# A change to a kernel

A Trainium2 kernel in raw Bass. Each change is traced through the code before it is run; then its result is given, and at the end why.

## The inputs

From the reference program:

~~~python
kernel_name = 'mk_recurrent_d2_jaxref_r8_03f8a8'
~~~

The reference program's inputs, by name, type and shape:

~~~text
L0_attn_x: float32 [8, 512, 128]
L0_attn_Wz: float32 [128, 128]
L0_attn_bz: float32 [128]
L0_attn_Wx: float32 [128, 128]
L0_attn_bx: float32 [128]
L0_attn_WB: float32 [128, 16]
L0_attn_bB: float32 [16]
L0_attn_WC: float32 [128, 16]
L0_attn_bC: float32 [16]
L0_attn_Wdt: float32 [128, 128]
L0_attn_bdt: float32 [128]
L0_attn_A_log: float32 [128, 16]
L0_attn_Wout: float32 [128, 128]
L0_attn_bout: float32 [128]
L0_ffn_router_w: float32 [8, 128]
L0_ffn_w1_w: float32 [8, 512, 128]
L0_ffn_w1_b: float32 [8, 512]
L0_ffn_w2_w: float32 [8, 128, 512]
L0_ffn_w2_b: float32 [8, 128]
L0_ffn_wg_w: float32 [8, 512, 128]
L0_ffn_wg_b: float32 [8, 512]
L1_attn_WQ: float32 [128, 128]
L1_attn_WK: float32 [128, 128]
L1_attn_WV: float32 [128, 128]
L1_ffn_w_ln1: float32 [128]
L1_ffn_Wq: float32 [128, 1024]
L1_ffn_Wkva: float32 [128, 48]
L1_ffn_Wkvb: float32 [16, 512]
L1_ffn_Wo: float32 [1024, 128]
L1_ffn_w_ln2: float32 [128]
L1_ffn_Wgate: float32 [128, 8]
L1_ffn_expert_bias: float32 [8]
L1_ffn_Wg: float32 [8, 128, 64]
L1_ffn_Wu: float32 [8, 128, 64]
L1_ffn_Wd: float32 [8, 64, 128]
L1_ffn_sWg: float32 [1, 128, 64]
L1_ffn_sWu: float32 [1, 128, 64]
L1_ffn_sWd: float32 [1, 64, 128]
~~~

## The kernel

This version passes the check below. Parts that the changes do not touch are left out, as marked.

~~~python
from contextlib import ExitStack
import numpy as np
import concourse.bass as bass
from concourse import mybir
ALU = mybir.AluOpType
ACT = mybir.ActivationFunctionType
AX = mybir.AxisListType.X
F32 = mybir.dt.float32
BF16 = mybir.dt.bfloat16
F32R = mybir.dt.float32r
U32 = mybir.dt.uint32
P = 128
B, L = 8, 512
J = L // P
NS = 16
E, FF = 8, 512
FT = FF // P
# ... lines 18 to 21 left out
MT = E * I1 // P
# ... lines 23 to 38 left out
    ("before", [P, P]), ("ones", [P, P]), ("steps", [P, T]), ("tiles", [P, NT]),
# ... lines 40 to 46 left out
LAYER0_ONLY = {"before", "ones", "steps", "tiles", "router0"}
# ... lines 48 to 54 left out
def two_layers(nc, x, w, out, xs, ys):
    with ExitStack() as ctx:
        def sb(name, shape, dt=F32):
            return ctx.enter_context(nc.sbuf_tensor(name, shape, dt))
        def sems(names, scope=ctx):
            return [scope.enter_context(nc.semaphore(n)) for n in names.split()]
# ... lines 61 to 67 left out
        bank = [ctx.enter_context(nc.psum_tensor(f"bank{i}", [P, 2, L], F32)) for i in range(4)]
        def bk(i):
            return bank[i // 2][:, i % 2, :]
# ... lines 71 to 83 left out
        scan = scan_tiles(nc, ctx)
        gate2 = sb("gate2", [P, 2, T])
        slot2 = sb("slot2", [P, 2, T], U32)
        bias_cols = nc.dram_tensor("bias_cols", (E, P, 2 * FT), F32, kind="Internal").ap()
# ... lines 88 to 92 left out
        expert_of = only0.enter_context(nc.sbuf_tensor("expert_of", [P, NT], U32))
        token_of = only0.enter_context(nc.sbuf_tensor("token_of", [P, NT], U32))
        bias16 = only0.enter_context(nc.sbuf_tensor("bias16", [3, E * P], BF16))
        bcol = only0.enter_context(nc.sbuf_tensor("bcol", [P, E * XB // P], F32))
        w2 = only0.enter_context(nc.sbuf_tensor("w2", [P, E * FF], F32))
        ones16 = only0.enter_context(nc.sbuf_tensor("ones16", [3, P], BF16))
        xn_t_all = only0.enter_context(nc.sbuf_tensor("xn_t_all", [P, B * L], F32))
# ... lines 100 to 109 left out
        with ExitStack() as own:
# ... lines 111 to 117 left out
            with nc.Block() as block:
                @block.sync
                def _(sp):
# ... lines 121 to 126 left out
                    sp.dma_start(b2[:, :], biases.rearrange("(e k) -> e k", e=E)[:, 2 * FF:].rearrange("e (k c) -> e k c", c=E)).then_inc(setup_in, 16)
                    sp.wait_ge(setup_bias, 5)
                    for part in range(3):
                        sp.dma_start(bias16[part:part + 1, :], bias_part[:, part, :]).then_inc(setup_rows, 16)
                    sp.wait_ge(setup_done, 1)
                    sp.dma_start(bias_cols.rearrange("e p c -> p e c"),
                                 bcol[:, :].rearrange("p (e k) -> p e k", e=E)[:, :, 0:2 * FT]).then_inc(setup_rows, 16)
# ... lines 134 to 151 left out
                    nc.vector.tensor_copy(ident16[:], c["ident"][:])
# ... lines 153 to 189 left out
                def _(pe):
# ... lines 191 to 199 left out
                    nc.tensor.transpose(bk(4)[:, 0:E * XB // P], bias_rows[:, :], c["ident"][0:E * XB // P, 0:E * XB // P]).then_inc(setup_mm, 1)
# ... lines 201 to 219 left out
def scan_tiles(nc, ctx):
    def sb(name, shape, dt=F32):
        return ctx.enter_context(nc.sbuf_tensor("sc_" + name, shape, dt))
# ... lines 223 to 229 left out
class Scan:
# ... lines 231 to 233 left out
    def project(self, what, to, xn_t):
        s, c = self.s, self.c
        weight, rows, sem = {"dt": (c["wdt"][:], P, "sc_dtp"), "bc": (c["wbc"][:, 0:2 * NS], 2 * NS, "sc_bcp"),
                             "x": (c["wx"][:], P, "sc_xp"), "z": (c["wz"][:], P, "sc_zp")}[what]
        self.nc.tensor.matmul(to[0:rows, :], weight, xn_t, start=True, stop=True).then_inc(s[sem], 1)
    def project_out(self, pe, b, to):
        pe.wait_ge(self.s["sc_yz"], b + 1)
        for j in range(J):
            last = self.nc.tensor.matmul(to[:, j * P:(j + 1) * P], self.v["y"][:, 0, j * P:(j + 1) * P], self.c["wout"][:],
                                         start=True, stop=True)
        last.then_inc(self.s["sc_outp"], 1)
    def store_bc(self, sp, b):
        sp.wait_ge(self.s["sc_bc"], b + 1)
        sp.dma_start(self.bc_d[b], self.v["bc32"][:, :]).then_inc(self.s["sc_bc_out"], 16)
    def load_rows(self, eng, b, k, what):
        n = b * NC + k
        if k == 0:
            eng.wait_ge(self.s["sc_bc_out"], 16 * (b + 1))
        if n >= 2:
            eng.wait_ge(self.s["sc_ub" if what == 0 else "sc_hc"], n - 1)
        first = NS * what + PER * k
        eng.dma_start(self.v["bc_wide"][:, n % 2, what, :, :],
                      self.bc_d[b, first:first + PER, :].partition_broadcast(P)).then_inc(self.rows_in[what][n % 2], 16)
    def take_bc(self, act, b, at):
        act.wait_ge(self.s["sc_bcp"], b + 1)
        if b >= 1:
            act.wait_ge(self.s["sc_bc_out"], 16 * b)
        self.nc.scalar.activation(self.v["bc32"][:], at[0:2 * NS, :], ACT.Identity,
                                  bias=self.c["bbc"][0:2 * NS, :]).then_inc(self.s["sc_bc"], 1)
    def take_dt(self, act, b, at):
        af, v, s, c = self.nc.scalar.activation, self.v, self.s, self.c
        act.wait_ge(s["sc_dtp"], b + 1)
        if b >= 1:
            act.wait_ge(s["sc_dt"], b)
        af(v["log_dt"][:], at, ACT.Abs, bias=c["bdt"][:])
        af(v["relu_dt"][:], at, ACT.Relu, bias=c["bdt"][:]).then_inc(s["sc_dtr"], 1)
        act.wait_ge(s["sc_dtr"], b + 1)
        af(v["log_dt"][:], v["log_dt"][:], ACT.Exp, scale=-1.0).then_inc(s["sc_exp"], 1)
    def logarithm(self, act, b):
        act.wait_ge(self.s["sc_exp"], b + 1)
        self.nc.scalar.activation(self.v["log_dt"][:], self.v["log_dt"][:], ACT.Ln, bias=1.0).then_inc(self.s["sc_parts"], 1)
    def take_z(self, act, b, at):
        act.wait_ge(self.s["sc_zp"], b + 1)
        if b >= 1:
            act.wait_ge(self.s["sc_yz"], b)
        self.nc.scalar.activation(self.v["z"][:], at, ACT.Tanh, bias=self.half_bz[:], scale=0.5).then_inc(self.s["sc_z"], 1)
# ... lines 280 to 290 left out
    def make_dt(self, dve, b):
# ... lines 292 to 295 left out
        self.nc.vector.tensor_tensor(v["dt"][:], v["relu_dt"][:], v["log_dt"][:], ALU.add).then_inc(s["sc_dt"], 1)
    def make_u(self, dve, b, at):
        s, v = self.s, self.v
        dve.wait_ge(s["sc_xp"], b + 1)
        dve.wait_ge(s["sc_dt"], b + 1)
        self.nc.vector.scalar_tensor_tensor(v["u"][:], at, self.c["bx"][:], v["dt"][:], ALU.add, ALU.mult).then_inc(s["sc_u"], 1)
    def enter(self, dve, b, k):
        n, s, v = b * NC + k, self.s, self.v
        if k == 0:
            dve.wait_ge(s["sc_u"], b + 1)
# ... lines 306 to 314 left out
    def step(self, dve, b, k):
# ... lines 316 to 318 left out
        self.nc.vector.tensor_tensor_scan(merged(v["state"][:]), merged(v["a"][:, n % 2, :, :]), merged(v["ub"][:]), 0.0,
                                          ALU.mult, ALU.add).then_inc(s["sc_scan"], 1)
# ... lines 321 to 328 left out
    def add(self, dve, b, k):
# ... lines 330 to 333 left out
        self.nc.vector.tensor_tensor(v["y"][:], v["y"][:], v["ub"][:], ALU.add).then_inc(s["sc_add"], 1)
    def gate(self, dve, b):
        s, v = self.s, self.v
        dve.wait_ge(s["sc_add"], (NC - 1) * (b + 1))
        self.nc.vector.tensor_tensor(v["y"][:, 1, :], v["y"][:, 0, :], v["y"][:, 1, :], ALU.add).then_inc(s["sc_sum"], 1)
        dve.wait_ge(s["sc_sum"], b + 1)
        dve.wait_ge(s["sc_z"], b + 1)
        self.nc.vector.scalar_tensor_tensor(v["y"][:, 0, :], v["z"][:], 1.0, v["y"][:, 1, :], ALU.add, ALU.mult).then_inc(s["sc_yz"], 1)
    def finish(self, dve, b, at):
        dve.wait_ge(self.s["sc_outp"], b + 1)
        self.nc.vector.scalar_tensor_tensor(self.v["rows"][:, b % 3, :, :], at.rearrange("p (j d) -> p j d", j=J), 0.5,
                                            self.c["bout"][:].unsqueeze(1).to_broadcast([P, J, P]),
                                            ALU.mult, ALU.add).then_inc(self.s["sc_rows"], 1)
def route(nc, sems_of_stage, bk, c, x, xs, t):
    xn_t_all, eps = t["xn_t_all"], t["eps"]
    PARTS = 4
    taken = []
    with ExitStack() as own:
        def sb(name, shape, dt=F32):
            return own.enter_context(nc.sbuf_tensor(name, shape, dt))
# ... lines 354 to 382 left out
        scan = t["scan_of"]
        x_v = x.rearrange("b (j p) d -> b p j d", p=P)
        with nc.Block() as block:
            @block.sync
            def _(sp):
# ... lines 388 to 395 left out
                sp.dma_start(t["w2"][:, :].rearrange("p (e f) -> p e f", e=E),
                             t["w"]["wexp"].rearrange("p (e f) -> p e f", e=E)[:, :, 2 * FF:]).then_inc(t["late_in"], 16)
# ... lines 398 to 406 left out
                for low in (0, 64):
                    for table, name, half in ((t["cos_q"], "cos", even), (t["sin_q"], "sin", odd)):
                        rows = t["w"][name][half, :].unsqueeze(1).to_broadcast([16, 4, L])
# ... lines 410 to 415 left out
                for b in range(SCANNED, B):
                    sp.wait_ge(s["xnt_ready"], b + 1)
                    sp.dma_start(t["xnt_d"][b], xn_t_all[:, b * L:(b + 1) * L]).then_inc(t["late_in"], 16)
# ... lines 419 to 423 left out
            def _(pe):
                mm = nc.tensor.matmul
                mm(bk(5)[:, 0:P], c["ones"][:], c["before"][:], start=True, stop=True)
                mm(bk(5)[:, P:P + 1], c["before"][:], c["ones"][:, 0:1], start=True, stop=True).then_inc(s["counted_psum"], 1)
                for b in range(B + 1):
                    if b < B:
# ... lines 430 to 432 left out
                        for j in range(J):
                            last = nc.tensor.transpose(bk(b % 4)[:, j * P:(j + 1) * P], rows_all[:, b * J + j, :], c["ident"][:])
                        last.then_inc(s["xnt_psum"], 1)
                    if b >= 1:
                        pe.wait_ge(s["xnt_ready"], b)
                        for i in range(J * (b - 1), J * b):
                            last = mm(bk(4)[:, i * E:(i + 1) * E], xn_t_all[:, i * P:(i + 1) * P], c["router0"][:],
                                      start=True, stop=True)
                last.then_inc(s["logits_ready"], 1)
                scan.project("dt", bk(6), xn_t_all[:, 0:L])
                scan.project("bc", bk(7), xn_t_all[:, 0:L])
                pe.wait_ge(s["picked_ready"], 1)
                pe.wait_ge(s["lane_ready"], 1)
                mm(bk(5)[:, 0:T * E], c["before"][:], picked[:].rearrange("p a b -> p (a b)"), start=True, stop=True)
                mm(bk(0)[:, 0:T * E], c["ones"][:], picked[:].rearrange("p a b -> p (a b)"), start=True,
                   stop=True).then_inc(s["counts_psum"], 1)
                pe.wait_ge(scan.s["sc_dtr"], 1)
                scan.project("x", bk(6), xn_t_all[:, 0:L])
                pe.wait_ge(scan.s["sc_bc"], 1)
                scan.project("z", bk(7), xn_t_all[:, 0:L])
                for i in range(T):
# ... lines 454 to 456 left out
                    for k in range(2):
                        last = mm(bk(3)[:, 0:2 * NT], at_place[:, i, k, :], named[:, i, k, :, :].rearrange("p a m -> p (a m)"),
# ... lines 459 to 461 left out
            def _(act):
                af = nc.scalar.activation
                act.wait_ge(s["counted_psum"], 1)
                af(counted[:], bk(5)[:, 0:P], ACT.Copy).then_inc(s["counted_ready"], 1)
                af(lane[:], bk(5)[:, P:P + 1], ACT.Copy).then_inc(s["lane_ready"], 1)
                for b in range(B + 1):
                    if b < B:
                        act.wait_ge(s["var_ready"], b + 1)
                        af(std[:, b * J:(b + 1) * J], mv[:, b * J:(b + 1) * J, 1], ACT.Sqrt, bias=eps[:]).then_inc(s["std_ready"], 1)
                    if b >= 1:
                        act.wait_ge(s["xnt_psum"], b)
                        af(xn_t_all[:, (b - 1) * L:b * L], bk((b - 1) % 4), ACT.Copy).then_inc(s["xnt_ready"], 1)
                act.wait_ge(s["shifted"], 1)
                af(prob[:], prob[:], ACT.Exp).then_inc(s["exp_ready"], 1)
                scan.take_bc(act, 0, bk(7))
                scan.take_dt(act, 0, bk(6))
                scan.logarithm(act, 0)
                scan.take_z(act, 0, bk(7))
                act.wait_ge(s["lane_ready"], 1)
                for part in range(PARTS):
                    lo, hi = part * T // PARTS, (part + 1) * T // PARTS
                    act.wait_ge(s["tile_ready"], part + 1)
                    for i in range(lo, hi):
                        af(named[:, i, :, 0, :], at_tile[:, i, :, :], ACT.Copy, scale=float(i))
                    af(named[:, lo:hi, :, 1, :], at_tile[:, lo:hi, :, :], ACT.Copy, scale=lane[:]).then_inc(s["named_ready"], 1)
            @block.vector
            def _(dve):
# ... lines 489 to 511 left out
                for k in range(2):
                    link(v.scalar_tensor_tensor(chosen[:], rank[:], float(k), prob[:], ALU.is_equal, ALU.mult))
                    link(v.tensor_reduce(t["gate2"][:, k, 0:T].unsqueeze(2), chosen[:], AX, ALU.add))
# ... lines 515 to 518 left out
                for e in range(E):
                    last = v.tensor_tensor_scan(slot[:].rearrange("p i e -> p (i e)")[:, e * T:(e + 1) * T], c["ones"][:, 0:T],
                                                upto[:, e, :], 0.0, ALU.mult, ALU.add)
# ... lines 522 to 527 left out
                link(v.tensor_reduce(n_tiles[:].unsqueeze(2), over, AX, ALU.add))
                link(v.tensor_tensor_scan(first[:], c["ones"][:, 0:E], n_tiles[:], 0.0, ALU.mult, ALU.add))
                link(v.tensor_tensor(first[:], first[:], n_tiles[:], ALU.subtract))
                link(v.scalar_tensor_tensor(upto[:], first[:].unsqueeze(2).to_broadcast([P, E, T]), float(P), upto[:],
                                            ALU.mult, ALU.add))
                link(v.tensor_tensor(slot[:], bk(5)[:, 0:T * E].rearrange("p (i e) -> p i e", e=E),
                                     upto[:].rearrange("p e i -> p i e"), ALU.add))
                for k in range(2):
                    link(v.scalar_tensor_tensor(chosen[:], rank[:], float(k), slot[:], ALU.is_equal, ALU.mult))
                    link(v.tensor_reduce(slot_f[:, k, :].unsqueeze(2), chosen[:], AX, ALU.add))
# ... lines 538 to 543 left out
                for part in range(PARTS):
                    lo, hi = part * T // PARTS, (part + 1) * T // PARTS
# ... lines 546 to 548 left out
                                    ALU.is_equal).then_inc(s["tile_ready"], 1)
                    shape = [P, hi - lo, 2, P]
                    v.tensor_tensor(at_place[:, lo:hi, :, :], counted[:].unsqueeze(1).unsqueeze(1).to_broadcast(shape),
                                    place[:, :, lo:hi].rearrange("p k i -> p i k").unsqueeze(3).to_broadcast(shape),
                                    ALU.is_equal).then_inc(s["place_ready"], 1)
                for h in range(0, NT, 32):
                    n = min(32, NT - h)
                    reached = cmp_a[:].rearrange("p a b c -> p (a b) c")[:, 0:n, :]
                    link(v.tensor_tensor(reached, c["tiles"][:, h:h + n].unsqueeze(2).to_broadcast([P, n, E]),
                                         first[:].unsqueeze(1).to_broadcast([P, n, E]), ALU.is_ge))
                    link(v.tensor_reduce(expert_f[:, h:h + n].unsqueeze(2), reached, AX, ALU.add))
                link(v.tensor_scalar(expert_f[:], expert_f[:], -1.0, None, ALU.add))
                link(v.tensor_copy(t["expert_of"][:], expert_f[:]))
                link(v.memset(t["scan"]["a"][:, :, :, 0:1], 0.0))
                scan.make_dt(dve, 0)
                scan.make_u(dve, 0, bk(6))
                dve.wait_ge(s["tokens_psum"], 1)
                link(v.tensor_copy(token_f[:], bk(3)[:, NT:2 * NT]))
                link(v.scalar_tensor_tensor(token_f[:], bk(3)[:, 0:NT], float(P), token_f[:], ALU.mult, ALU.add))
                link(v.tensor_copy(t["token_of"][:], token_f[:]))
        nc.all_engine_barrier(sems_to_clear=span(taken))
SCAN_TILE, TILES_A_CHUNK = -3, 3
def experts0(nc, sems_of_stage, bk, c, xs, ys, t):
    w2, bias16, ones16, expert_of, wexp, bias_cols = t["w2"], t["bias16"], t["ones16"], t["expert_of"], t["w"]["wexp"], t["bias_cols"]
    xn_t_all, scan = t["xn_t_all"], t["scan_of"]
    taken = []
# ... lines 575 to 589 stand in the diff
        w_in = sems_of_stage(" ".join(f"w_in{k}" for k in range(WB)), own, taken)
        def chunk_due(m):
            n, rest = divmod(m - SCAN_TILE, TILES_A_CHUNK)
            return (n // NC, n % NC) if rest == 0 and 0 <= n < SCANNED * NC else None
        def scan_due(m):
            at = chunk_due(m)
            return at[0] if at is not None and at[1] == 0 else None
        with nc.Block() as block:
            @block.sync
            def _(sp):
                def stage(m):
                    if m >= WB:
                        sp.wait_ge(s["hid_ready"], m - WB + 1)
                    e = sp.value_load(expert_of[0:1, m:m + 1], min_val=0, max_val=E - 1)
                    sp.dma_start(wst[:, m % WB, 0:2 * FF], wexp[:, bass.ds(e * XW, 2 * FF)]).then_inc(w_in[m % WB], 16)
                    sp.dma_start(wst[:, m % WB, 2 * FF:], bias_cols[bass.ds(e, 1)].rearrange("o p c -> (o p) c")).then_inc(w_in[m % WB], 16)
                def put(k):
                    sp.wait_ge(s["yrow_ready"], (k + 1) * part)
                    rows = ys[k * (part * P):(k + 1) * (part * P)]
# ... lines 609 to 617 stand in the diff
            @block.tensor
            def _(pe):
                mm = nc.tensor.matmul
                def turn_rows(m):
                    pe.wait_ge(tokens_in[m % FETCHED], 16 * (m // FETCHED + 1))
                    if m >= 1:
# ... lines 624 to 637 stand in the diff
                    e = pe.value_load(expert_of[0:1, m:m + 1], min_val=0, max_val=E - 1)
                    pe.wait_ge(s["hid_ready"], m + 1)
                    if m >= 1:
# ... lines 641 to 647 stand in the diff
                turn_rows(1)
# ... lines 649 to 674 stand in the diff
                def take_rows(m):
                    act.wait_ge(s["xcol_psum"], m + 1)
                    if m >= 3:
                        act.wait_ge(s["up_psum"], m - 2)
                    af(xcol[:, m % 3, :], bk(4)[:, 0:P], ACT.Copy).then_inc(s["xcol_ready"], 1)
                def take_outputs(m):
                    act.wait_ge(s["down_psum"], m + 1)
                    af(yrow[:, m, :], bk(5)[:, 0:P], ACT.Copy).then_inc(s["yrow_ready"], 1)
                scan.decay(act, 0, 0)
                scan.decay(act, 0, 1)
                take_rows(0)
                take_rows(1)
                for m in range(NT + 2):
                    if m >= NT:
# ... lines 689 to 711 stand in the diff
            @block.gpsimd
            def _(pool):
                for m in range(NT):
                    if m >= FETCHED:
                        pool.wait_ge(s["xcol_psum"], m - FETCHED + 1)
# ... lines 717 to 726 stand in the diff
                for m in range(NT, NT + 8):
                    for what, after in ((0, 6), (1, 8)):
                        if (at := chunk_due(m - after)) is not None:
                            scan.load_rows(pool, *at, what)
            @block.vector
            def _(dve):
                v = nc.vector
                for m in range(SCAN_TILE, NT + 2):
# ... lines 735 to 746 stand in the diff
                        if at[1] == NC - 1:
                            scan.gate(dve, at[0])
                    if (at := chunk_due(m)) is not None:
                        scan.enter(dve, *at)
                    if (at := chunk_due(m - 1)) is not None:
# ... lines 752 to 764 stand in the diff
    n = prob.shape[1]
    def over(col):
        return small[:, :, col:col + 1].to_broadcast([P, n, E])
    link(v.tensor_reduce(small[:, :, 0:1], prob[:], AX, ALU.max))
    v.tensor_tensor(prob[:], prob[:], over(0), ALU.subtract).then_inc(s["shifted"], 1)
    dve.wait_ge(s["exp_ready"], turn + 1)
    link(v.tensor_reduce(small[:, :, 1:2], prob[:], AX, ALU.add))
    link(v.reciprocal(small[:, :, 2:3], small[:, :, 1:2]))
    link(v.tensor_tensor(prob[:], prob[:], over(2), ALU.mult))
    other = prob[:].unsqueeze(2).to_broadcast([P, n, E, E])
    mine = prob[:].unsqueeze(3).to_broadcast([P, n, E, E])
    v.tensor_tensor(cmp_a[:], other, mine, ALU.is_gt)
    link(v.tensor_tensor(cmp_b[:], other, mine, ALU.is_equal))
    lower = c["lower"][:].rearrange("p (a b) -> p a b", a=E).unsqueeze(1).to_broadcast([P, n, E, E])
    link(v.tensor_tensor(cmp_b[:], cmp_b[:], lower, ALU.mult))
    link(v.tensor_tensor(cmp_a[:], cmp_a[:], cmp_b[:], ALU.add))
    link(v.tensor_reduce(rank[:].unsqueeze(3), cmp_a[:], AX, ALU.add))
    if not normalise:
        v.scalar_tensor_tensor(gates[:], rank[:], 1.5, prob[:], ALU.is_lt, ALU.mult).then_inc(s["gates_ready"], 1)
        return
    link(v.scalar_tensor_tensor(gates[:], rank[:], 1.5, prob[:], ALU.is_lt, ALU.mult))
    link(v.tensor_reduce(small[:, :, 3:4], gates[:], AX, ALU.add))
    link(v.reciprocal(small[:, :, 2:3], small[:, :, 3:4]))
    v.tensor_tensor(gates[:], gates[:], over(2), ALU.mult).then_inc(s["gates_ready"], 1)
SLOTS = 24
WHEN = dict(
# ... lines 791 to 794 left out
    turn_gates=41, gate_hidden=44, down=46, final=47, result=48)
SCANNED, SCAN_START, SCAN_STRIDE = 3, -14, 4
SCAN_PIECES = {
    10: dict(fetch=(-16, None), bc=(-14, 6), store=(-13, None), dt=(-8, 5), log=(-7, None), make_dt=(-4, None), x=(-3, 7),
             z=(10, 5), gate=(32, None), out=(34, 7)),
    18: dict(fetch=(-21, None), bc=(-15, 6), store=(-14, None), dt=(-15, 5), log=(-14, None), make_dt=(-4, None), x=(-1, 7),
             z=(2, 5), gate=(32, None), out=(33, 7)),
    2: dict(fetch=(-28, None), bc=(-23, 6), store=(-22, None), dt=(-6, 5), log=(-5, None), make_dt=(-4, None), x=(-1, 6),
# ... lines 803 to 809 left out
def layer1(nc, sems_of_stage, bk, bank, c, x, ys, out, t):
    vaug, wvo, scan, cos_k, sin_k, cos_q, sin_q = (t[k] for k in "vaug wvo scan_of cos_k sin_k cos_q sin_q".split())
# ... lines 812 to 814 left out
    with ExitStack() as own:
        def sb(name, shape, dt=F32):
            return own.enter_context(nc.sbuf_tensor(name, shape, dt))
# ... lines 818 to 831 left out
        turned = sb("turned", [P, 2, L])
        cmp_a, cmp_b = (turned[:, i, 0:J * E * E].rearrange("p (j a b) -> p j a b", j=J, a=E) for i in range(2))
# ... lines 834 to 870 left out
        def scan_start(b):
            return SCAN_START + SCAN_STRIDE * NC * (b - SCANNED)
        def scan_due(slot, what):
            for b in range(SCANNED, B):
                after, bank_of = SCAN_PIECES[scan_start(b) % SLOTS][what]
                if slot == scan_start(b) + after:
                    return b, bank_of
        def chunk_due(slot, after):
            n, rest = divmod(slot - after - SCAN_START, SCAN_STRIDE)
            return (SCANNED + n // NC, n % NC) if rest == 0 and 0 <= n < (B - SCANNED) * NC else None
# ... lines 881 to 884 left out
        with nc.Block() as block:
            @block.sync
            def _(sp):
# ... lines 888 to 891 left out
                def fetch_turned(b):
                    if b > SCANNED:
# ... lines 894 to 907 left out
                def maximum_rows(quad):
                    sp.wait_ge(s["nmt_ready"], quad + 1)
                    pair = 2 * (quad % 2)
                    for par in range(2):
                        row = 64 * par + KQ
                        sp.dma_start(q_all[row:row + 1, quad // 2 % 3, pair:pair + 2, :].bitcast(F32),
# ... lines 914 to 927 left out
                def spread_gates(b):
# ... lines 929 to 932 left out
                    for half in range(2):
                        sp.dma_start(gate_wide[64 * half:64 * half + 64, :, :],
                                     gate_d[b, half:E:2, :].partition_broadcast(64)).then_inc(s["gates_in"], 16)
# ... lines 936 to 938 left out
                for slot in range(SLOT0, SLOT1):
# ... lines 940 to 959 left out
                    if (at := scan_due(slot, "fetch")) is not None:
                        fetch_turned(at[0])
                    if (at := scan_due(slot, "store")) is not None:
# ... lines 963 to 967 left out
            def _(pe):
                mm = nc.tensor.matmul
                tr = nc.tensor.transpose
                ident = c["ident"]
# ... lines 972 to 977 left out
                def scores(slot):
                    quad, r = divmod(slot, 6)
                    kg, pr = divmod(r, 2)
                    b, pair = quad // 4, 2 * (quad % 2) + pr
# ... lines 982 to 987 left out
                    for kt, at in key_groups[kg]:
                        n = L - kt * P
                        for par in range(2):
                            rows = slice(64 * par, 64 * par + KD)
                            mm(bank[1][:, par, at:at + n], kk[rows, b % 2, kt * P:(kt + 1) * P],
                               q_all[rows, quad // 2 % 3, pair, kt * P:L].bitcast(F32), start=True, stop=False)
                        for par in range(2):
                            last = mm(bank[1][:, par, at:at + P], t["ident16"][:], t["mask_t16"][:], start=False, stop=True)
                    last.then_inc(s["st_psum"], 1)
                def weigh(quad, kg):
# ... lines 998 to 1004 left out
                    for kt, at in key_groups[kg]:
                        for pr in range(2):
                            for par in range(2):
                                row = 32 * (2 * pr + par)
                                last = mm(bk(4)[row:row + 32, kt * P:L], vaug[:, b % 2, kt, :],
# ... lines 1010 to 1012 left out
                def maxima(quad, j):
                    pr, g = divmod(j, KG)
                    b, pair = quad // 4, 2 * (quad % 2) + pr
# ... lines 1016 to 1020 left out
                    for i, at in query_groups[g]:
                        n = (i + 1) * P
                        for par in range(2):
                            rows = slice(64 * par, 64 * par + KQ)
                            mm(bank[0][:, par, at:at + n], q_all[rows, quad // 2 % 3, pair, i * P:(i + 1) * P], kr[rows, b % 2, 0:n],
                               start=True, stop=False)
                        for par in range(2):
                            last = mm(bank[0][:, par, at + i * P:at + n], t["ident16"][:], t["mask16"][:], start=False, stop=True)
                    last.then_inc(s["max_psum"], 1)
                def turn_maxima(quad):
                    pe.wait_ge(s["max_used"], 6 * (quad + 1))
                    to = claim(7, s["nmt_ready"], quad + 1)
                    for i in range(J):
                        last = tr(to[0:4, i * P:(i + 1) * P], neg_max[:, quad % 2, i, :], ident[:])
                    last.then_inc(s["nmt_psum"], 1)
                def rows_to_t(to, rows, sem):
                    for j in range(J):
                        last = tr(to[:, j * P:(j + 1) * P], rows[:, j, :], ident[:])
                    last.then_inc(s[sem], 1)
                def queries(b, tile):
                    pe.wait_ge(s["xrt_ready"], b + 1)
                    for kind in range(2):
                        last = mm(claim(5 + kind, s["rope_used"], 2 * b + tile + 1), wq_kind[:, kind, tile, :], xr_t[:],
                                  start=True, stop=True)
                    last.then_inc(s["rope_psum"], 1)
                def latents(b, tile):
                    mm(claim(7, s["lat_ready"], 2 * b + tile + 1), wq_kind[:, 2, tile, :], xr_t[:],
                       start=True, stop=True).then_inc(s["lat_psum"], 1)
                def gate_part(b, n, to):
                    mm(claim(to, s["silu1_ready"], (MT + 1) * b + n + 1), c["wg1"][:, n * P:(n + 1) * P], xm_t[:],
                       start=True, stop=True).then_inc(s["g1_psum"], 1)
                def up_part(b, n, to):
                    mm(claim(to, s["hm1_ready"], (MT + 1) * b + n + 1), c["wu1"][:, n * P:(n + 1) * P], xm_t[:],
                       start=True, stop=True).then_inc(s["u1_psum"], 1)
                for slot in range(SLOT0, SLOT1):
# ... lines 1056 to 1065 left out
                    if (at := scan_due(slot, "out")) is not None:
                        scan.project_out(pe, at[0], claim(at[1], scan.s["sc_rows"], at[0] + 1))
                    if (at := scan_due(slot, "z")) is not None:
                        scan.project("z", claim(at[1], scan.s["sc_z"], at[0] + 1), xn_ts[:])
                    if (at := scan_due(slot, "bc")) is not None:
                        pe.wait_ge(s["xts_in"], 16 * (at[0] - SCANNED + 1))
                        scan.project("bc", claim(at[1], scan.s["sc_bc"], at[0] + 1), xn_ts[:])
                    if (at := scan_due(slot, "dt")) is not None:
                        scan.project("dt", claim(at[1], scan.s["sc_dtr"], at[0] + 1), xn_ts[:])
                    if (at := scan_due(slot, "x")) is not None:
                        scan.project("x", claim(at[1], scan.s["sc_u"], at[0] + 1), xn_ts[:])
                    if (b := due(slot, "attention")) is not None:
                        pe.wait_ge(s["yn_ready"], 4 * (b + 1))
                        to = claim(5, s["x2_ready"], b + 1)
                        for j in range(J):
                            for g in range(4):
                                last = mm(to[:, j * P:(j + 1) * P], o[:, (4 * b + g) % HEADS_KEPT, j * P:(j + 1) * P], wvo[:, g, :], start=(g == 0), stop=(g == 3))
# ... lines 1083 to 1092 left out
                    if (b := due(slot, "key")) is not None:
                        pe.wait_ge(s["xrt_ready"], b + 1)
                        mm(claim(5, s["k_used"], b + 1), wk_kind[:, 0, :], xr_t[:], start=True, stop=True)
                        mm(claim(6, s["k_used"], b + 1), wk_kind[:, 1, :], xr_t[:], start=True, stop=True).then_inc(s["k_psum"], 1)
                    if (b := due(slot, "router")) is not None:
                        pe.wait_ge(s["xmt_ready"], b + 1)
                        to = claim(7, s["logits_used"], b + 1)
                        for j in range(J):
                            last = mm(to[:, j * E:(j + 1) * E], xm_t[:, j * P:(j + 1) * P], c["router1"][:], start=True, stop=True)
# ... lines 1102 to 1110 left out
                    if (b := due(slot, "values")) is not None:
                        to = claim(5, s["vaug_ready"], b + 1)
                        for j in range(J):
                            last = mm(to[:, j * LAT:(j + 1) * LAT], xr_t[:, j * P:(j + 1) * P], c["wlat"][:], start=True, stop=True)
# ... lines 1115 to 1136 left out
                    if (b := due(slot, "qk1")) is not None:
                        pe.wait_ge(s["xnt_ready"], b + 1)
                        mm(claim(5, s["qk1_ready"], 2 * b + 1), c["wq1"][:], xn_t[:], start=True, stop=True).then_inc(s["qk1_psum"], 1)
                        mm(claim(6, s["qk1_ready"], 2 * b + 2), c["wk1"][:], xn_t[:], start=True, stop=True).then_inc(s["qk1_psum"], 1)
# ... lines 1141 to 1181 left out
            def _(act):
                af = nc.scalar.activation
                def exponentials(slot):
# ... lines 1185 to 1190 left out
                    af(probs[:, slot % RING, :, 0:width], bank[1][:, :, 0:width], ACT.Exp, scale=0.125).then_inc(s["p_ready"], 1)
                def take_quad(quad):
# ... lines 1193 to 1195 left out
                    af(o[:, quad % HEADS_KEPT, :], bk(4), ACT.Copy).then_inc(s["o_ready"], 1)
                def take_maxima(quad):
# ... lines 1198 to 1200 left out
                    af(neg_max_t[:, quad % 2, :], bk(7)[0:4, :], ACT.Copy).then_inc(s["nmt_ready"], 1)
                def latents(b, tile):
# ... lines 1203 to 1208 left out
                    af(q_kind[:, 2, :], bk(7), ACT.Copy).then_inc(s["lat_ready"], 1)
                def silus(b, first, last_n, banks):
                    for n, at in zip(range(first, last_n), banks):
# ... lines 1212 to 1214 left out
                        af(hm[:, n, :], bk(at), ACT.Silu).then_inc(s["silu1_ready"], 1)
                for slot in range(SLOT0, SLOT1):
# ... lines 1217 to 1232 left out
                    if (b := due(slot, "silu0")) is not None:
                        act.wait_ge(s["moe0_ready"], b + 1)
                        af(grow0[:], expert_out[:, 0, :, :], ACT.Silu).then_inc(s["silu0_ready"], 1)
# ... lines 1236 to 1240 left out
                    if (b := due(slot, "turn_xn")) is not None:
                        act.wait_ge(s["xnt_psum"], b + 1)
                        af(xn_t[:], bk(5), ACT.Copy).then_inc(s["xnt_ready"], 1)
                    if (b := due(slot, "turn_xr")) is not None:
                        act.wait_ge(s["xrt_psum"], b + 1)
                        af(xr_t[:], bk(6), ACT.Copy, scale=c["ln1"][:]).then_inc(s["xrt_ready"], 1)
                    if (b := due(slot, "turn2")) is not None:
                        act.wait_ge(s["xmt_psum"], b + 1)
                        act.wait_ge(s["ssq_ready"], b + 1)
                        af(xm_t[:], bk(7), ACT.Copy, scale=c["ln2"][:]).then_inc(s["xmt_ready"], 1)
                    if (b := due(slot, "router")) is not None:
                        act.wait_ge(s["shifted"], b + 1)
                        af(prob[:], prob[:], ACT.Exp).then_inc(s["exp_ready"], 1)
                    if (b := due(slot, "key")) is not None:
                        act.wait_ge(s["kk_ready"], b + 1)
                        af(kr[:, b % 2, :], kk[:, b % 2, :], ACT.Copy).then_inc(s["kr_ready"], 1)
# ... lines 1257 to 1260 left out
                    if (b := due(slot, "values")) is not None:
                        act.wait_ge(s["vaug_psum"], b + 1)
                        af(vaug[:, b % 2, :, 0:LAT], bk(5)[:, 0:J * LAT].rearrange("p (j f) -> p j f", j=J), ACT.Copy).then_inc(s["vaug_ready"], 1)
# ... lines 1264 to 1267 left out
                    if (b := due(slot, "turn_gates")) is not None:
# ... lines 1269 to 1271 left out
                        af(gates_t, bk(6)[0:E, :], ACT.Copy).then_inc(s["gates_t_ready"], 1)
                    if (b := due(slot, "qk1")) is not None:
                        for n, to in ((0, q1), (1, k1)):
                            act.wait_ge(s["qk1_psum"], 2 * b + n + 1)
                            af(to[:], bk(5 + n), ACT.Copy, scale=(float(P) ** -0.5 if n == 0 else 1.0)).then_inc(s["qk1_ready"], 1)
                        act.wait_ge(s["v1_psum"], b + 1)
                        af(v1[:].rearrange("p j d -> p (j d)"), bk(7), ACT.Copy).then_inc(s["v1_ready"], 1)
# ... lines 1279 to 1287 left out
                    if (b := due(slot, "turn1")) is not None:
                        if b >= 2:
                            act.wait_ge(s["hm_ready"], b - 1)
                        for g in range(KG):
                            width = sum(L - kt * P for kt, _ in key_groups[g])
                            act.wait_ge(s["pt_psum"], 3 * b + g + 1)
                            af(p1_t[:, g, 0:width], bk(5 + g)[:, 0:width], ACT.Copy).then_inc(s["pt_ready"], 1)
                    if (b := due(slot, "final")) is not None:
                        act.wait_ge(s["moe_ready"], b + 1)
                        af(ffn[:], x2[:].rearrange("p j d -> p (j d)"), ACT.Silu).then_inc(s["silu_ready"], 1)
# ... lines 1298 to 1328 left out
            def _(dve):
# ... lines 1330 to 1340 left out
                def rope(b, tile):
# ... lines 1342 to 1354 left out
                    v.tensor_tensor(turned[:, 1, :], bk(6), cos_q[:], ALU.mult).then_inc(s["rope_used"], 1)
                    dve.wait_ge(s["rope_used"], 2 * b + tile + 1)
                    v.tensor_tensor(q_kind[:, 0, :], q_kind[:, 0, :], turned[:, 0, :], ALU.subtract).then_inc(s["rope_ready"], 1)
                    v.tensor_tensor(q_kind[:, 1, :], q_kind[:, 1, :], turned[:, 1, :], ALU.add).then_inc(s["rope_ready"], 1)
# ... lines 1359 to 1362 left out
                for slot in range(SLOT0, SLOT1):
# ... lines 1364 to 1397 left out
                    if (b := due(slot, "end0")) is not None:
                        dve.wait_ge(s["silu0_ready"], b + 1)
                        dve.wait_ge(scan.s["sc_rows"], b + 1)
                        link(v.tensor_tensor(grow0[:], t["scan"]["rows"][:, b % 3, :, :], grow0[:], ALU.mult))
# ... lines 1402 to 1409 left out
                    if (b := due(slot, "attention")) is not None:
# ... lines 1411 to 1413 left out
                        v.tensor_tensor(x2[:], xn[:, b % ROWS_KEPT, :, :], bk(5).rearrange("p (j d) -> p j d", j=J), ALU.add).then_inc(s["x2_ready"], 1)
# ... lines 1415 to 1432 left out
                    if (b := due(slot, "key")) is not None:
# ... lines 1434 to 1437 left out
                        v.scalar_tensor_tensor(turned[:, 0, :], bk(6), c["one_row"][:], sin_k[:], ALU.add, ALU.mult).then_inc(s["k_used"], 1)
                        dve.wait_ge(s["k_used"], b + 1)
                        v.tensor_tensor(kk[:, b % 2, :], kk[:, b % 2, :], turned[:, 0, :], ALU.add).then_inc(s["kk_ready"], 1)
                    if (b := due(slot, "router")) is not None:
                        dve.wait_ge(s["logits_psum"], b + 1)
                        v.tensor_tensor(prob[:], bk(7)[:, 0:J * E].rearrange("p (j e) -> p j e", j=J),
                                        c["bias1"][:].unsqueeze(1).to_broadcast([P, J, E]), ALU.add).then_inc(s["logits_used"], 1)
# ... lines 1445 to 1478 left out
                    if (b := due(slot, "down")) is not None:
                        dve.wait_ge(s["moe_psum"], b + 1)
                        v.tensor_tensor(x2[:], x2[:], bk(5).rearrange("p (j d) -> p j d", j=J), ALU.add).then_inc(s["moe_ready"], 1)
                    if (b := due(slot, "result")) is not None:
                        dve.wait_ge(s["silu_ready"], b + 1)
                        link(v.tensor_tensor(rows_of(ffn), srow[:, b % 2, :, :], rows_of(ffn), ALU.mult))
                        v.tensor_tensor(rows_of(ffn), rows_of(ffn), xt[:, b % 3, :, :], ALU.add).then_inc(s["out_ready"], 1)
# ... lines 1486 to 1493 left out
def shape_tables():
# ... lines 1495 to 1508 left out
    part = np.arange(96) % 32
# ... lines 1510 to 1521 left out
def lay_out(i):
# ... lines 1523 to 1533 left out
    bc = np.concatenate([i["L0_attn_WB"], i["L0_attn_WC"]], axis=1)
# ... lines 1535 to 1541 left out
    down = i["L1_ffn_Wd"].reshape(MT, P, P).transpose(1, 0, 2)
# ... lines 1543 to 1580 left out
~~~

## The check

Each version is built for the chip and then run in the instruction-level simulator with its race detector on. The run must end, and the outputs must be finite and agree with the reference within bounds. A version can fail by a data race, a semaphore race, a deadlock, NaN or inf, wrong values, a read of memory that it has not written, or a refusal by the build. The simulator fills memory that was never written with NaN and refuses most reads of bytes that still belong to an earlier tile.

## Change 1, to the kernel above

~~~diff
--- before.py
+++ after.py
@@ -575,15 +575,18 @@
     with ExitStack() as own:
         def sb(name, shape, dt=F32):
             return own.enter_context(nc.sbuf_tensor(name, shape, dt))
-        WB = 4
+        WB = 5
         PARTS = 8
         part = NT // PARTS
         xrow = sb("xrow", [P, NT, P])
         xcol = sb("xcol", [P, 3, P])
         wst = sb("wst", [P, WB, XS])
-        gel = sb("gel", [P, 2, FT, P])
-        hid = sb("hid", [P, 3, FT, P])
+        gel = sb("gel", [P, 3, FT, P])
+        hid = sb("hid", [P, 4, FT, P])
         yrow = xrow
+        beside = bk(4)
+        def inner(m):
+            return ((0, 1), (2, 3), (6, 7))[m % 3]
         names = "xcol_psum xcol_ready gate_psum up_psum gel_ready hid_ready down_psum yrow_ready y_out"
         s = dict(zip(names.split(), sems_of_stage(names, own, taken)))
         tokens_in = t["tokens_in"]
@@ -609,9 +612,9 @@
                     sp.dma_start(rows.rearrange("(m p) d -> p m d", p=P), yrow[:, k * part:(k + 1) * part, :]).then_inc(s["y_out"], 16)
                 for m in range(NT):
                     stage(m)
-                    if (b := scan_due(m + 6)) is not None and b >= 1:
+                    if (b := scan_due(m + 5)) is not None and b >= 1:
                         scan.store_bc(sp, b)
-                    if m % part == WB and m > part:
+                    if m % part == 4 and m > part:
                         put(m // part - 1)
                 put(PARTS - 1)
                 sp.wait_ge(s["y_out"], 16 * PARTS)
@@ -624,14 +627,13 @@
                         pe.wait_ge(s["xcol_ready"], m)
                     nc.tensor.transpose(bk(4)[:, 0:P], xrow[:, m, :], c["ident"][:]).then_inc(s["xcol_psum"], 1)
                 def up(m):
-                    pair = 2 * (m % 2)
                     pe.wait_ge(w_in[m % WB], 32 * (m // WB + 1))
-                    if m >= 2:
-                        pe.wait_ge(s["hid_ready"], m - 1)
+                    if m >= 3:
+                        pe.wait_ge(s["hid_ready"], m - 2)
                     pe.wait_ge(s["xcol_ready"], m + 1)
                     for half, sem in ((0, "gate_psum"), (1, "up_psum")):
                         for f in range(FT):
-                            last = mm(bk(pair + half)[:, f * P:(f + 1) * P], wst[:, m % WB, half * FF + f * P:half * FF + (f + 1) * P],
+                            last = mm(bk(inner(m)[half])[:, f * P:(f + 1) * P], wst[:, m % WB, half * FF + f * P:half * FF + (f + 1) * P],
                                       xcol[:, m % 3, :], start=True, stop=True)
                         last.then_inc(s[sem], 1)
                 def down(m):
@@ -641,7 +643,7 @@
                         pe.wait_ge(s["yrow_ready"], m)
                     mm(bk(5)[:, 0:P], ones16[:], bias16[:, bass.ds(e * P, P)], start=True, stop=False)
                     for f in range(FT):
-                        last = mm(bk(5)[:, 0:P], hid[:, m % 3, f, :], w2[:, bass.ds(e * FF + f * P, P)],
+                        last = mm(bk(5)[:, 0:P], hid[:, m % 4, f, :], w2[:, bass.ds(e * FF + f * P, P)],
                                   start=False, stop=(f == FT - 1))
                     last.then_inc(s["down_psum"], 1)
                 turn_rows(0)
@@ -649,26 +651,36 @@
                 for m in range(NT + 2):
                     if m < NT:
                         up(m)
+                    if (b := scan_due(m + 12)) is not None and b >= 1:
+                        pe.wait_ge(s["xcol_ready"], m + 2)
+                        scan.project("dt", beside, xn_t_all[:, b * L:(b + 1) * L])
+                    if (b := scan_due(m + 10)) is not None and b >= 1:
+                        pe.wait_ge(s["xcol_ready"], m + 2)
+                        scan.project("bc", beside, xn_t_all[:, b * L:(b + 1) * L])
+                    if (b := scan_due(m + 2)) is not None and b >= 1:
+                        pe.wait_ge(s["xcol_ready"], m + 2)
+                        scan.project("x", beside, xn_t_all[:, b * L:(b + 1) * L])
+                    if (b := scan_due(m - 2)) is not None and b >= 1:
+                        pe.wait_ge(s["xcol_ready"], m + 2)
+                        scan.project_out(pe, b - 1, beside)
+                    if (b := scan_due(m - 3)) is not None and b >= 1:
+                        pe.wait_ge(s["xcol_ready"], m + 2)
+                        scan.project("z", beside, xn_t_all[:, b * L:(b + 1) * L])
+                    if m >= 2:
+                        down(m - 2)
+                    if (b := scan_due(m + 12)) is not None and b >= 1:
+                        pe.wait_ge(scan.s["sc_dtr"], b + 1)
+                    if (b := scan_due(m + 10)) is not None and b >= 1:
+                        pe.wait_ge(scan.s["sc_bc"], b + 1)
+                    if (b := scan_due(m + 2)) is not None and b >= 1:
+                        pe.wait_ge(scan.s["sc_u"], b + 1)
+                    if (b := scan_due(m - 2)) is not None and b >= 1:
+                        pe.wait_ge(scan.s["sc_rows"], b)
+                    if (b := scan_due(m - 3)) is not None and b >= 1:
+                        pe.wait_ge(scan.s["sc_z"], b + 1)
                     if m + 2 < NT:
                         turn_rows(m + 2)
-                    if m >= 2:
-                        down(m - 2)
-                    if (b := scan_due(m + 11)) is not None and b >= 1:
-                        if b >= 2:
-                            pe.wait_ge(scan.s["sc_rows"], b - 1)
-                        scan.project("dt", bk(6), xn_t_all[:, b * L:(b + 1) * L])
-                        pe.wait_ge(scan.s["sc_z"], b)
-                        scan.project("bc", bk(7), xn_t_all[:, b * L:(b + 1) * L])
-                    if (b := scan_due(m + 3)) is not None and b >= 1:
-                        pe.wait_ge(scan.s["sc_dtr"], b + 1)
-                        scan.project("x", bk(6), xn_t_all[:, b * L:(b + 1) * L])
-                    if (b := scan_due(m - 1)) is not None and b >= 1:
-                        pe.wait_ge(scan.s["sc_u"], b + 1)
-                        scan.project_out(pe, b - 1, bk(6))
-                        pe.wait_ge(scan.s["sc_bc"], b + 1)
-                        scan.project("z", bk(7), xn_t_all[:, b * L:(b + 1) * L])
-                pe.wait_ge(scan.s["sc_rows"], SCANNED - 1)
-                scan.project_out(pe, SCANNED - 1, bk(6))
+                scan.project_out(pe, SCANNED - 1, beside)
             @block.scalar
             def _(act):
                 af = nc.scalar.activation
@@ -689,23 +701,23 @@
                         take_outputs(m - 2)
                         continue
                     act.wait_ge(s["gate_psum"], m + 1)
-                    if m >= 2:
-                        act.wait_ge(s["hid_ready"], m - 1)
+                    if m >= 3:
+                        act.wait_ge(s["hid_ready"], m - 2)
                     for f in range(FT):
-                        last = af(gel[:, m % 2, f, :], bk(2 * (m % 2))[:, f * P:(f + 1) * P], ACT.Gelu,
+                        last = af(gel[:, m % 3, f, :], bk(inner(m)[0])[:, f * P:(f + 1) * P], ACT.Gelu,
                                   bias=wst[:, m % WB, 2 * FF + f:2 * FF + f + 1])
                     last.then_inc(s["gel_ready"], 1)
+                    if (b := scan_due(m + 12)) is not None and b >= 1:
+                        scan.take_dt(act, b, beside)
+                    if (b := scan_due(m + 10)) is not None and b >= 1:
+                        scan.take_bc(act, b, beside)
+                        scan.logarithm(act, b)
+                    if (b := scan_due(m - 3)) is not None and b >= 1:
+                        scan.take_z(act, b, beside)
                     if m + 2 < NT:
                         take_rows(m + 2)
                     if m >= 2:
                         take_outputs(m - 2)
-                    if (b := scan_due(m + 10)) is not None and b >= 1:
-                        scan.take_bc(act, b, bk(7))
-                        scan.take_dt(act, b, bk(6))
-                    if (b := scan_due(m + 8)) is not None and b >= 1:
-                        scan.logarithm(act, b)
-                    if (b := scan_due(m - 2)) is not None and b >= 1:
-                        scan.take_z(act, b, bk(7))
                     if (at := chunk_due(m + 1)) is not None and at[1] % 2 == 0:
                         scan.decay(act, *at)
                         scan.decay(act, at[0], at[1] + 1)
@@ -717,10 +729,8 @@
                     nc.gpsimd.indirect_dma_start(
                         out=xrow[:, m, :], out_offset=None, in_=xs[0:B * L],
                         in_offset=bass.IndirectOffsetOnAxis(ap=t["token_of"][:, m:m + 1], axis=0)).then_inc(tokens_in[m % FETCHED], 16)
-                    if m < 2:
-                        scan.load_rows(pool, 0, 0, m)
-                    elif m < 4:
-                        scan.load_rows(pool, 0, 1, m - 2)
+                    if 3 <= m < 7:
+                        scan.load_rows(pool, 0, (m - 3) // 2, (m - 3) % 2)
                     for what, after in ((0, 6), (1, 8)):
                         if (at := chunk_due(m - after)) is not None and at >= (0, 2):
                             scan.load_rows(pool, *at, what)
@@ -735,12 +745,12 @@
                     if 0 <= m < NT:
                         dve.wait_ge(s["up_psum"], m + 1)
                         dve.wait_ge(s["gel_ready"], m + 1)
-                        if m >= 3:
-                            dve.wait_ge(s["down_psum"], m - 2)
+                        if m >= 4:
+                            dve.wait_ge(s["down_psum"], m - 3)
                         for f in range(FT):
-                            last = v.scalar_tensor_tensor(hid[:, m % 3, f, :], bk(2 * (m % 2) + 1)[:, f * P:(f + 1) * P],
+                            last = v.scalar_tensor_tensor(hid[:, m % 4, f, :], bk(inner(m)[1])[:, f * P:(f + 1) * P],
                                                           wst[:, m % WB, 2 * FF + FT + f:2 * FF + FT + f + 1],
-                                                          gel[:, m % 2, f, :], ALU.add, ALU.mult)
+                                                          gel[:, m % 3, f, :], ALU.add, ALU.mult)
                         last.then_inc(s["hid_ready"], 1)
                     if (at := chunk_due(m - 3)) is not None and at[1] >= 1:
                         scan.add(dve, *at)
@@ -752,13 +762,13 @@
                         scan.step(dve, *at)
                     if (at := chunk_due(m - 2)) is not None:
                         if at[1] == 0 and at[0] >= 1:
-                            scan.finish(dve, at[0] - 1, bk(6))
+                            scan.finish(dve, at[0] - 1, beside)
                         scan.weigh(dve, *at)
                     if (b := scan_due(m + 4)) is not None and b >= 1:
                         scan.make_dt(dve, b)
                     if (b := scan_due(m + 2)) is not None and b >= 1:
-                        scan.make_u(dve, b, bk(6))
-                scan.finish(dve, SCANNED - 1, bk(6))
+                        scan.make_u(dve, b, beside)
+                scan.finish(dve, SCANNED - 1, beside)
         nc.all_engine_barrier(sems_to_clear=span(taken))
 def top_two(v, dve, link, t, s, normalise, turn=0):
     prob, small, gates, rank, cmp_a, cmp_b, c = (t[k] for k in "prob small gates rank cmp_a cmp_b c".split())
~~~

### Trace

1. Hunks in order.
- H1: `WB` 4→5; `gel` 2→3 slots; `hid` 3→4 slots; `beside = bk(4)`; `inner(m)` rotates bank pairs (0,1), (2,3), (6,7).
- H2 (SP): `store_bc` at `scan_due(m + 5)`; `put` test uses literal 4.
- H3 (PE `up`): banks from `inner(m)`; `hid_ready` wait m-2 from m≥3.
- H4 (PE `down`): `hid[:, m % 4]`.
- H5 (PE loop): all scan projections go to bank 4, each after `xcol_ready` ≥ m+2; consumer waits stand before `turn_rows(m + 2)`; `down` moves before `turn_rows`; the final `sc_rows` wait is removed.
- H6 (ACT): `gel` slot m%3, bank `inner(m)[0]`; `take_dt`, `take_bc`, `logarithm`, `take_z` move before `take_rows`, reading bank 4.
- H7 (Pool): first four `load_rows` at m=3..6.
- H8, H9 (DVE): `hid` m%4, `down_psum` wait m-3; `finish`, `make_u` read bank 4.

2. Timetable. `scan_due(x)=b` when x = -3+3·NC·b =: S. NC, NT and FETCHED are defined in lines left out. PE: dt at m=S-12, bc S-10, x S-2, out(b-1) S+2, z S+3. ACT: `take_dt` S-12, `take_bc` and `logarithm` S-10, `take_z` S+3. DVE: `make_dt` S-4, `make_u` S-2, `finish(b-1)` S+2. SP: `store_bc` S-5. Each consumer shares its producer's trip. Two projections share a trip only if 3·NC is a difference between {+2,+3} and {-12,-10,-2}: 14, 12, 4, 15, 13, 5, so NC=4 or 5. The unchanged layer1 has `scan_start(b) % SLOTS` = (-14+4·NC·k) mod 24 among keys 10, 18, 2: NC=8 gives 10, 18, 26→2, in the printed key order (NC=2 also fits the residues; NC=4 gives 10, 2, 18, 10, 2, also within the keys; NC=5 gives 6, outside). With NC=2, S(1)=3 puts the passing `scan_due(m + 11)` at a negative trip, so NC=2 is out. With NC=4, S(1)=9 puts it at m=-2, never issued, so the passing kernel would hang; NC=4 is out too. NC=8 remains the smallest fit: S=21, 45. Trips: dt 9, 33; bc 11, 35; x 19, 43; out 23, 47; z 24, 48. No collision.

3. Bank 4, write after read. Does a projection overwrite the transposed rows early? In trip m the last transpose issued is tile m+1; `take_rows(m+1)` brings `xcol_ready` to m+2, and the PE waits for exactly m+2. That copy sits in ACT trip m-1, so the wait is met. The next transpose `turn_rows(m + 2)` follows the wait on `sc_dtr`, `sc_bc`, `sc_u`, `sc_rows` or `sc_z`. In `take_dt` both Abs and Relu read the bank; `sc_dtr` rides on the second, and the Trainium skill (PSUM — Partial Sum Buffer) states the ScalarE queue is strict FIFO. That pair is unchanged code, and `sc_dtr` guarded the bank in `route` as well. Consecutive trips 23 (out) and 24 (z): the `sc_rows` ≥ b wait in trip 23 precedes z. Every matmul there has `start=True`, so stale written-bits play no part.

4. Final `project_out(pe, 2, beside)` without the `sc_rows` wait. Trip 47 already waited `sc_rows` ≥ 2, trip 48 `sc_z` ≥ 3. The last transpose's reader is covered by `up(NT-1)` waiting `xcol_ready` ≥ NT. The removed wait is subsumed.

5. Deadlock, dt trip 9. PE: `up(9)`, dt, `down(7)`, wait `sc_dtr` ≥ 2. ACT trip 9: gelu, `take_dt(1)` needs `sc_dtp` ≥ 2 (issued) and `sc_dt` ≥ 1 (from `route`). For b=2, `sc_dt` ≥ 2 comes from DVE trip 17. `down(7)` needs `hid_ready` ≥ 8 and `yrow_ready` ≥ 7 (`take_outputs(6)`, ACT trip 8). ACT meets `take_rows(11)` only after `take_dt`. No cycle.

6. bc trip 11. `take_bc(1)` waits `sc_bc_out` ≥ 16, `take_bc(2)` ≥ 32 from SP trip 16. `logarithm` waits `sc_exp` ≥ b+1, raised in trip 9. SP trip 16: `stage(16)` needs `hid_ready` ≥ 12, then `sc_bc` ≥ 2 from ACT trip 11. Both lie behind it.

7. x trip 19. PE waits `sc_u` ≥ 2 before `turn_rows(21)`. DVE trip 19 needs `up_psum` ≥ 20, `gel_ready` ≥ 20, `down_psum` ≥ 16, all issued earlier. Scan work in DVE trips ≤19: `enter` at m needs rows from Pool, and `step` at m+1 needs decay from ACT trip ≤ m-1. Pool loads chunk n (due d=3n-3) at trip d+6−? : `chunk_due(m - 6)` means Pool trip d+6 = 3n+3, waiting `xcol_psum` ≥ 3n+4-FETCHED. Chunk 7 enters at DVE trip 18; Pool trip 24 needs `xcol_psum` ≥ 25-FETCHED, while the PE holds at 21 transposes: safe for FETCHED ≥ 4. `weigh` of chunk 6 (DVE trip 17) needs Pool trip 23; `weigh` of chunk 7 is trip 20, after `make_u`. In the passing code Pool trip 26 served DVE trip 20 while PE `up(23)`-style waits on `hid_ready` held transposes near 24, and trip-23 waits were similar; the bound there was FETCHED ≥ 3 or so. FETCHED itself is in left-out lines.

8. out trip 23. `project_out` waits `sc_yz` ≥ 1: `gate` follows `add` of chunk 7 at DVE trip 18+3=21, earlier. PE then waits `sc_rows` ≥ 1 from `finish` in DVE trip 23, having issued 25 transposes. DVE trip 21 enters chunk 8: Pool trip 27, `xcol_psum` ≥ 28-FETCHED ≤ 25 for FETCHED ≥ 3. `finish` precedes `weigh(8)`. Pool trip 27 also waits `sc_bc_out` ≥ 32 (SP trip 16). z trip 24: `take_z(1)` waits `sc_yz` ≥ 1, met; it depends on ACT only.

9. Pool start. Loads n=0,1 at trips 3..6 carry no `sc_ub`/`sc_hc` wait (n<2). DVE enters chunk 0 at m=-3, before `hid(0)`, so it needs Pool trip 3; `weigh(0)` at m=-1 needs Pool trip 4; `enter(1)` at trip 0 follows `hid(0)`. Pool trip 4 waits `xcol_psum` ≥ 5-FETCHED at worst, and the PE transposes tiles 0..4 without any `hid_ready` wait before `up(3)`. No cycle. Order on Pool: (0,1,1) at trip 6 precedes (0,2,0) at trip 9, so the `rows_in` counts keep their order.

10. Rings. `up(m)` reuses the banks of m-3: `hid_ready` ≥ m-2 marks `hid(m-3)` done, which itself waited on `gel_ready`. `gel` slot m%3: same wait on ACT. `hid` slot m%4: `down_psum` ≥ m-3 marks `down(m-4)`. `wst` slot m%5: `hid_ready` ≥ m-4 marks tile m-5 read; `w_in` target 32·(m//5+1). Banks 6 and 7, used in `route`, are behind its `all_engine_barrier`. `xcol` slot unchanged. `put` trips are as before.

11. `u` and `relu_dt` overwrites. `make_u(b)` is unmoved on DVE. `take_dt` keeps its `sc_dt` wait. `z` keeps `sc_yz`.

12. Space. `gel` +2 KiB, `hid` +2 KiB, `wst` + XS·4 ≈ (1024+8)·4 = 4128 bytes: about 8 KiB per partition. The other allocations are left out, so the total cannot be formed. One more semaphore `w_in4`.

13. Forecast. No race or cycle follows from the printed lines. The riskiest new access is a projection into bank 4 between transposes, closed by `pe.wait_ge(s["xcol_ready"], m + 2)` before it and the consumer waits before `turn_rows(m + 2)`. Residual risks: a hang if FETCHED is below 4, then SBUF space. The version is expected to pass.

Verdict before the run: it passes the check (chance of passing: 77 in 100).

### Result

The version passed the check.

## Why change 1 passed

A near version failed with a data race:

~~~text
PsumBankConflict: PSUM bank conflict (core 0): PE WRITE(bank2) and the earlier Activation READ(bank2) both use PSUM bank 4, partitions 0-31, and nothing orders them: the earlier instruction is Activation instruction #83 and engine PE is only synchronized with Activation instructions through #78.
Prior Instruction I-6656 : ACT Activation wait:S[up_psum]>=2 out=[dt.float32@xcol_set+128:[[384, 128], [1, 128]]] in=[dt.float32@bank2_set:[[1024, 128], [1, 128]], 0, 1, 0] func=ActivationFunctionType.Copy  update:S[xcol_ready]++1
[cut]
~~~

From that version to this one (the hunks that bear on the fault; 3 others are left out):

~~~diff
--- before.py
+++ after.py
@@ -585,7 +585,7 @@
         hid = sb("hid", [P, 4, FT, P])
         yrow = xrow
-        turned, outputs = bk(4)[:, 0:P], bk(4)[:, P:2 * P]
+        beside = bk(4)
         def inner(m):
-            return ((0, 1), (2, 3), (5, 6))[m % 3]
+            return ((0, 1), (2, 3), (6, 7))[m % 3]
         names = "xcol_psum xcol_ready gate_psum up_psum gel_ready hid_ready down_psum yrow_ready y_out"
         s = dict(zip(names.split(), sems_of_stage(names, own, taken)))
@@ -642,7 +642,7 @@
                     if m >= 1:
                         pe.wait_ge(s["yrow_ready"], m)
-                    mm(outputs, ones16[:], bias16[:, bass.ds(e * P, P)], start=True, stop=False)
+                    mm(bk(5)[:, 0:P], ones16[:], bias16[:, bass.ds(e * P, P)], start=True, stop=False)
                     for f in range(FT):
-                        last = mm(outputs, hid[:, m % 4, f, :], w2[:, bass.ds(e * FF + f * P, P)],
+                        last = mm(bk(5)[:, 0:P], hid[:, m % 4, f, :], w2[:, bass.ds(e * FF + f * P, P)],
                                   start=False, stop=(f == FT - 1))
                     last.then_inc(s["down_psum"], 1)
@@ -652,25 +652,34 @@
                     if m < NT:
                         up(m)
-                    if m + 2 < NT:
-                        turn_rows(m + 2)
+                    if (b := scan_due(m + 12)) is not None and b >= 1:
+                        pe.wait_ge(s["xcol_ready"], m + 2)
+                        scan.project("dt", beside, xn_t_all[:, b * L:(b + 1) * L])
+                    if (b := scan_due(m + 10)) is not None and b >= 1:
+                        pe.wait_ge(s["xcol_ready"], m + 2)
+                        scan.project("bc", beside, xn_t_all[:, b * L:(b + 1) * L])
+                    if (b := scan_due(m + 2)) is not None and b >= 1:
+                        pe.wait_ge(s["xcol_ready"], m + 2)
+                        scan.project("x", beside, xn_t_all[:, b * L:(b + 1) * L])
+                    if (b := scan_due(m - 2)) is not None and b >= 1:
+                        pe.wait_ge(s["xcol_ready"], m + 2)
+                        scan.project_out(pe, b - 1, beside)
+                    if (b := scan_due(m - 3)) is not None and b >= 1:
+                        pe.wait_ge(s["xcol_ready"], m + 2)
+                        scan.project("z", beside, xn_t_all[:, b * L:(b + 1) * L])
                     if m >= 2:
                         down(m - 2)
                     if (b := scan_due(m + 12)) is not None and b >= 1:
-                        pe.wait_ge(scan.s["sc_z"], b)
-                        scan.project("dt", bk(7), xn_t_all[:, b * L:(b + 1) * L])
+                        pe.wait_ge(scan.s["sc_dtr"], b + 1)
                     if (b := scan_due(m + 10)) is not None and b >= 1:
-                        pe.wait_ge(scan.s["sc_dtr"], b + 1)
-                        scan.project("bc", bk(7), xn_t_all[:, b * L:(b + 1) * L])
-                    if (b := scan_due(m + 3)) is not None and b >= 1:
                         pe.wait_ge(scan.s["sc_bc"], b + 1)
-                        scan.project("x", bk(7), xn_t_all[:, b * L:(b + 1) * L])
-                    if (b := scan_due(m - 1)) is not None and b >= 1:
+                    if (b := scan_due(m + 2)) is not None and b >= 1:
                         pe.wait_ge(scan.s["sc_u"], b + 1)
-                        scan.project_out(pe, b - 1, bk(7))
+                    if (b := scan_due(m - 2)) is not None and b >= 1:
+                        pe.wait_ge(scan.s["sc_rows"], b)
                     if (b := scan_due(m - 3)) is not None and b >= 1:
-                        pe.wait_ge(scan.s["sc_rows"], b)
-                        scan.project("z", bk(7), xn_t_all[:, b * L:(b + 1) * L])
-                pe.wait_ge(scan.s["sc_z"], SCANNED)
-                scan.project_out(pe, SCANNED - 1, bk(7))
+                        pe.wait_ge(scan.s["sc_z"], b + 1)
+                    if m + 2 < NT:
+                        turn_rows(m + 2)
+                scan.project_out(pe, SCANNED - 1, beside)
             @block.scalar
             def _(act):
@@ -680,8 +689,8 @@
                     if m >= 3:
                         act.wait_ge(s["up_psum"], m - 2)
-                    af(xcol[:, m % 3, :], turned, ACT.Copy).then_inc(s["xcol_ready"], 1)
+                    af(xcol[:, m % 3, :], bk(4)[:, 0:P], ACT.Copy).then_inc(s["xcol_ready"], 1)
                 def take_outputs(m):
                     act.wait_ge(s["down_psum"], m + 1)
-                    af(yrow[:, m, :], outputs, ACT.Copy).then_inc(s["yrow_ready"], 1)
+                    af(yrow[:, m, :], bk(5)[:, 0:P], ACT.Copy).then_inc(s["yrow_ready"], 1)
                 scan.decay(act, 0, 0)
                 scan.decay(act, 0, 1)
~~~

PSUM has to be guarded by bank and quadrant, not by address. The Trainium skill (PSUM — Partial Sum Buffer) states that two engines in one bank × quadrant collide even on disjoint columns, and the message agrees.

The near version put `turned` in `bk(4)[:, 0:P]` and `outputs` in `bk(4)[:, P:2 * P]`. The prior instruction, I-6656, waits `up_psum>=2` and writes `xcol` at offset 128, slot 1. That is `take_rows(4)` in ACT trip 2. PE trip 2 ran `turn_rows(4)`, then `down(0)`, which waits on `hid_ready` only. The PE's last ordering with ACT was likely `xcol_ready` ≥ 4. This fits #78 as `take_rows(3)`, followed by four Gelu instructions and then #83. The PE instruction is cut from the message; it is likely the bias matmul of `down(0)`.

In the passing version `down` writes `bk(5)[:, 0:P]`, ordered by `yrow_ready`. Bank 4 is still shared, and that is the weakest place. Each projection in the loop follows `pe.wait_ge(s["xcol_ready"], m + 2)`, the count that `take_rows(m + 1)` produces. `turn_rows(m + 2)` follows the wait on `sc_dtr`, `sc_bc`, `sc_u`, `sc_rows` or `sc_z`. The final `project_out` is covered by `up(NT - 1)` waiting `xcol_ready` ≥ NT. The pass is a simulator result; the chip was not run.

The trace in hindsight. Step 3 decided it: every PE write to bank 4 is ordered behind its last reader. It did not note that `down` stays in bank 5.

Step 9 is false in "transposes tiles 0..4 without any `hid_ready` wait". `down(0)` now precedes `turn_rows(4)` and waits `hid_ready` ≥ 1, so only tiles 0..3 are free. A count of 4 still meets Pool trip 4's 5-FETCHED.

Step 2 is false by its own tests in "NC=8 remains the smallest fit". NC=6 gives residue 10 each time, a printed key; 18 also causes no collision.

Steps 2 and 4 to 9 rested on the inferred NC or on left-out NT and FETCHED, and step 12 on left-out allocations; its XS of 1032 follows from the printed load of `bias_cols` into `wst[:, m % WB, 2 * FF:]`. The result settles the hang and space doubts.

To carry over. When PSUM banks are reassigned so that two uses share one bank, list every PE write to that bank and find the wait that puts it after the last ScalarE or VectorE read of the same bank × quadrant; disjoint columns give no protection.
